# Attention stage: score and row-maximum PSUM rings regrouped to three banks each with per-head exp, and softmax normalisation split between Vector and GpSimd

A Trainium2 kernel in raw Bass, reviewed for correctness before it was run.

## The reference

~~~python
import numpy as np
import jax
import jax.numpy as jnp
def _softmax(x, axis=-1):
    return jax.nn.softmax(x, axis=axis)
def _gelu(x):
    return jax.nn.gelu(x, approximate=True)
def _silu(x):
    return jax.nn.silu(x)
def _sigmoid(x):
    return jax.nn.sigmoid(x)
def _layernorm(x, axis=-1, eps=1e-05):
    m = jnp.mean(x, axis=axis, keepdims=True)
    v = jnp.var(x, axis=axis, keepdims=True)
    return (x - m) / jnp.sqrt(v + eps)
def _scatter_add(tgt, idx, src, axis=0):
    return tgt.at[idx].add(src)
def _segment_sum(src, seg, n):
    return jax.ops.segment_sum(src, seg, n)
kernel_name = 'mk_prb_d1_jaxref_r4_622d3a'
def setup_inputs(seed: int=0):
    np.random.seed(seed)
    _w = jnp.asarray
    def _L0_attn_setup():
        import jax, jax.numpy as jnp
        import numpy as np
        N_HEAD = 16
        N_KV = 4
        N_EMBD = 512
        HEAD_DIM = N_EMBD // N_HEAD
        GROUP = N_HEAD // N_KV
        key = jax.random.key(seed)
        ks = jax.random.split(key, 5)
        B, S = (2, 512)
        scale = 0.02
        return {'x': jax.random.normal(ks[0], (B, S, N_EMBD), dtype=jnp.float32), 'Wq': jax.random.normal(ks[1], (N_EMBD, N_EMBD), dtype=jnp.float32) * scale, 'Wk': jax.random.normal(ks[2], (N_EMBD, N_EMBD // GROUP), dtype=jnp.float32) * scale, 'Wv': jax.random.normal(ks[3], (N_EMBD, N_EMBD // GROUP), dtype=jnp.float32) * scale, 'Wo': jax.random.normal(ks[4], (N_EMBD, N_EMBD), dtype=jnp.float32) * scale}
    _L0_attn_in = _L0_attn_setup()
    def _L0_ffn_setup():
        import jax, jax.numpy as jnp
        import numpy as np
        B, S, H = (1, 256, 512)
        I = 352
        E = 32
        K = 6
        G = 8
        TG = 3
        NSH = 2
        SCALE = 16.0
        C = 96
        def _moe_forward(x3, gate_w, w_gate_up, w_down, ws_gate_up, ws_down):
            b, s, h = x3.shape
            x = x3.reshape(-1, h)
            T = x.shape[0]
            logits = x @ gate_w.T
            grouped = logits.reshape(T, G, E // G)
            group_scores = jnp.max(grouped, axis=-1)
            _, group_idx = jax.lax.top_k(group_scores, TG)
            group_keep = jnp.zeros((T, G), bool).at[jnp.arange(T)[:, None], group_idx].set(True)
            masked = jnp.where(group_keep[..., None], grouped, 0.0)
            scores = masked.reshape(T, E)
            probs = jax.nn.softmax(scores.astype(jnp.float32), axis=-1)
            topk_w, topk_idx = jax.lax.top_k(probs, K)
            topk_w = topk_w * SCALE
            flat_e = topk_idx.reshape(-1)
            tok_idx = jnp.repeat(jnp.arange(T), K)
            oh = jax.nn.one_hot(flat_e, E, dtype=jnp.int32)
            pos = jnp.take_along_axis(jnp.cumsum(oh, axis=0) - 1, flat_e[:, None], axis=1)[:, 0]
            valid = pos < C
            slot = jnp.where(valid, flat_e * C + pos, E * C)
            buf = jnp.zeros((E * C + 1, h), x.dtype).at[slot].set(x[tok_idx])
            xb = buf[:E * C].reshape(E, C, h)
            gu = jnp.einsum('ech,ehf->ecf', xb, w_gate_up)
            g, u = jnp.split(gu, 2, axis=-1)
            act = jax.nn.silu(g) * u
            yb = jnp.einsum('eci,eih->ech', act, w_down)
            yflat = jnp.concatenate([yb.reshape(E * C, h), jnp.zeros((1, h), yb.dtype)], axis=0)
            y_pairs = yflat[slot].reshape(T, K, h)
            out = jnp.einsum('tk,tkh->th', topk_w.astype(x.dtype), y_pairs)
            gu_s = x @ ws_gate_up
            gs, us = jnp.split(gu_s, 2, axis=-1)
            out = out + jax.nn.silu(gs) * us @ ws_down
            return out.reshape(b, s, h)
        key = jax.random.key(seed)
        ks = jax.random.split(key, 6)
        s = 0.02
        return {'hidden_states': jax.random.normal(ks[0], (B, S, H), jnp.float32), 'gate_w': jax.random.normal(ks[1], (E, H), jnp.float32) * s, 'w_gate_up': jax.random.normal(ks[2], (E, H, 2 * I), jnp.float32) * s, 'w_down': jax.random.normal(ks[3], (E, I, H), jnp.float32) * s, 'ws_gate_up': jax.random.normal(ks[4], (H, 2 * I * NSH), jnp.float32) * s, 'ws_down': jax.random.normal(ks[5], (I * NSH, H), jnp.float32) * s}
    _L0_ffn_in = _L0_ffn_setup()
    _d = {'L0_attn_x': _L0_attn_in['x'], 'L0_attn_Wq': _L0_attn_in['Wq'], 'L0_attn_Wk': _L0_attn_in['Wk'], 'L0_attn_Wv': _L0_attn_in['Wv'], 'L0_attn_Wo': _L0_attn_in['Wo'], 'L0_ffn_gate_w': _L0_ffn_in['gate_w'], 'L0_ffn_w_gate_up': _L0_ffn_in['w_gate_up'], 'L0_ffn_w_down': _L0_ffn_in['w_down'], 'L0_ffn_ws_gate_up': _L0_ffn_in['ws_gate_up'], 'L0_ffn_ws_down': _L0_ffn_in['ws_down']}
    _x0 = _d['L0_attn_x']
    _d['L0_attn_x'] = jax.random.normal(jax.random.fold_in(jax.random.key(seed), 1), (4, 2048, 512), dtype=_x0.dtype)
    del _x0
    return _d
def reference(L0_attn_x, L0_attn_Wq, L0_attn_Wk, L0_attn_Wv, L0_attn_Wo, L0_ffn_gate_w, L0_ffn_w_gate_up, L0_ffn_w_down, L0_ffn_ws_gate_up, L0_ffn_ws_down):
    def _L0_attn_ref(x, Wq, Wk, Wv, Wo):
        import jax, jax.numpy as jnp
        import numpy as np
        N_HEAD = 16
        N_KV = 4
        N_EMBD = 512
        HEAD_DIM = N_EMBD // N_HEAD
        GROUP = N_HEAD // N_KV
        B, S, _ = x.shape
        scale = HEAD_DIM ** (-0.5)
        q = (x @ Wq).reshape(B, S, N_KV, GROUP, HEAD_DIM)
        k = (x @ Wk).reshape(B, S, N_KV, HEAD_DIM)
        v = (x @ Wv).reshape(B, S, N_KV, HEAD_DIM)
        scores = jnp.einsum('bqkgd,bskd->bkgqs', q, k) * scale
        causal = jnp.triu(jnp.ones((S, S), dtype=bool), k=1)
        scores = jnp.where(causal, jnp.finfo(scores.dtype).min, scores)
        attn = jax.nn.softmax(scores, axis=-1)
        out = jnp.einsum('bkgqs,bskd->bqkgd', attn, v)
        out = out.reshape(B, S, N_EMBD)
        return out @ Wo
    def _L0_ffn_ref(hidden_states, gate_w, w_gate_up, w_down, ws_gate_up, ws_down):
        import jax, jax.numpy as jnp
        import numpy as np
        B, S, H = (1, 256, 512)
        I = 352
        E = 32
        K = 6
        G = 8
        TG = 3
        NSH = 2
        SCALE = 16.0
        C = 96
        def _moe_forward(x3, gate_w, w_gate_up, w_down, ws_gate_up, ws_down):
            b, s, h = x3.shape
            x = x3.reshape(-1, h)
            T = x.shape[0]
            logits = x @ gate_w.T
            grouped = logits.reshape(T, G, E // G)
            group_scores = jnp.max(grouped, axis=-1)
            _, group_idx = jax.lax.top_k(group_scores, TG)
            group_keep = jnp.zeros((T, G), bool).at[jnp.arange(T)[:, None], group_idx].set(True)
            masked = jnp.where(group_keep[..., None], grouped, 0.0)
            scores = masked.reshape(T, E)
            probs = jax.nn.softmax(scores.astype(jnp.float32), axis=-1)
            topk_w, topk_idx = jax.lax.top_k(probs, K)
            topk_w = topk_w * SCALE
            flat_e = topk_idx.reshape(-1)
            tok_idx = jnp.repeat(jnp.arange(T), K)
            oh = jax.nn.one_hot(flat_e, E, dtype=jnp.int32)
            pos = jnp.take_along_axis(jnp.cumsum(oh, axis=0) - 1, flat_e[:, None], axis=1)[:, 0]
            valid = pos < C
            slot = jnp.where(valid, flat_e * C + pos, E * C)
            buf = jnp.zeros((E * C + 1, h), x.dtype).at[slot].set(x[tok_idx])
            xb = buf[:E * C].reshape(E, C, h)
            gu = jnp.einsum('ech,ehf->ecf', xb, w_gate_up)
            g, u = jnp.split(gu, 2, axis=-1)
            act = jax.nn.silu(g) * u
            yb = jnp.einsum('eci,eih->ech', act, w_down)
            yflat = jnp.concatenate([yb.reshape(E * C, h), jnp.zeros((1, h), yb.dtype)], axis=0)
            y_pairs = yflat[slot].reshape(T, K, h)
            out = jnp.einsum('tk,tkh->th', topk_w.astype(x.dtype), y_pairs)
            gu_s = x @ ws_gate_up
            gs, us = jnp.split(gu_s, 2, axis=-1)
            out = out + jax.nn.silu(gs) * us @ ws_down
            return out.reshape(b, s, h)
        return _moe_forward(hidden_states, gate_w, w_gate_up, w_down, ws_gate_up, ws_down)
    x = L0_attn_x
    xn = _layernorm(x, axis=-1)
    x = x + _L0_attn_ref(xn, L0_attn_Wq, L0_attn_Wk, L0_attn_Wv, L0_attn_Wo) + _L0_ffn_ref(xn, L0_ffn_gate_w, L0_ffn_w_gate_up, L0_ffn_w_down, L0_ffn_ws_gate_up, L0_ffn_ws_down)
    return x
_drawn_inputs = setup_inputs
def setup_inputs(seed=0):
    import zlib
    import numpy as np
    out = dict(_drawn_inputs(seed))
    spreads = {}
    factors = {'L0_attn_Wq': 8.0,
     'L0_attn_Wk': 8.0,
     'L0_attn_Wv': 4.237,
     'L0_attn_Wo': 4.354,
     'L0_ffn_gate_w': 5.536,
     'L0_ffn_w_gate_up': 4.155,
     'L0_ffn_w_down': 4.193,
     'L0_ffn_ws_gate_up': 3.367,
     'L0_ffn_ws_down': 3.372}
    for name, (base, spread) in spreads.items():
        noise = np.random.default_rng([zlib.crc32(name.encode()), seed]).standard_normal(out[name].shape)
        drawn = base * np.exp(spread * noise) if base else spread * noise
        out[name] = jnp.asarray(drawn.astype(out[name].dtype))
    for name, factor in factors.items():
        out[name] = (out[name] * factor).astype(out[name].dtype)
    return out
~~~

## The kernel before

This version passed the check below.

Parts that the change does not touch are left out, as marked.

~~~python
from contextlib import ExitStack
import concourse.bass as bass
from concourse import mybir
ALU = mybir.AluOpType
ACT = mybir.ActivationFunctionType
AX = mybir.AxisListType
F32 = mybir.dt.float32
F32R = mybir.dt.float32r
BF16 = mybir.dt.bfloat16
U32 = mybir.dt.uint32
ds = bass.ds
P = 128
B, S, D = 4, 2048, 512
T = B * S
NH, NKV, HD = 16, 4, 32
GROUP = NH // NKV
KC = D // P
CH = 512
NT = CH // P
NC = T // CH
JC = S // CH
SCALE = HD ** -0.5
EPS = 1e-5
E, TOPK, NG, TG, CAP, I = 32, 6, 8, 3, 96, 352
GE = E // NG
ROUTE_SCALE = 16.0
ISH = 2 * I
FM = (ISH + P - 1) // P
FT = ISH - (FM - 1) * P
NOSLOT = 100000.0
IC = (I + P - 1) // P
IT = I - (IC - 1) * P
NKT = S // P
BG = B * NKV
NEG = -1.0e30
C_Q, C_K, C_V, C_G = 0, D, D + P, D + 2 * P
C_GU = C_G + E
WCOL = C_GU + 2 * ISH
def stage_a(nc, t, dbg=None):
    ctx = ExitStack()
    with ctx:
        def sb(name, shape, dt=F32):
            return ctx.enter_context(nc.sbuf_tensor(name, shape, dt))
        def ps(name, shape):
            return ctx.enter_context(nc.psum_tensor(name, shape, F32))
        def sem(name):
            return ctx.enter_context(nc.semaphore(name))
# ... lines 48 to 105 left out
        ACCB = 3
# ... lines 107 to 154 left out
        NACC = NKV + 3 + 2 * FM - 1
        FIRST_F = NKV + 3
# ... lines 157 to 163 left out
        NPC = len(pieces)
# ... lines 165 to 185 left out
        def _(sp):
            sp.dma_start(ident[:], t["ident"]).then_inc(cst_in, 16)
            sp.dma_start(uppf[:], t["upper"]).then_inc(cst_in, 16)
            sp.dma_start(cst[:], t["cst"]).then_inc(cst_in, 16)
# ... lines 190 to 236 left out
        @block.gpsimd
        def _(pool):
            pool.wait_ge(tab_init, 48)
            with pool.Fori(0, NC) as c:
                pool.wait_ge(slots_done, c + 1)
                pool.sem_inc(pool_pass, 1)
                for i in range(NT):
                    for k in range(TOPK):
# ... lines 245 to 247 left out
                        ).then_inc(tab_out, 16)
                pool.wait_ge(tab_out, c * (16 * NT * TOPK) + 16 * NT * TOPK)
                pool.sem_inc(pool_pass, 1)
            pool.wait_ge(tab_out, NC * (16 * NT * TOPK))
        @block.scalar
        def _(act):
# ... lines 254 to 257 left out
            for n in range(NPC):
                act.wait_ge(w_in[n % 2], 16 * (n // 2 + 1))
                nc.scalar.activation(pieces[n][1], staged(n), ACT.Copy).then_inc(w_hi_done, 1)
            def xhi(c):
                for k in range(KC):
                    act.wait_ge(xt_done, c * KC + k + 1)
                    nc.scalar.activation(x_hi[:, k, :], xtp[:, k % 2, :], ACT.Copy).then_inc(xhi_done, 1)
            def body(c, nxt):
                act.wait_ge(qkv_out, c * 80)
                for i in range(NKV + 1):
                    act.wait_ge(acc_done, c * NACC + i + 1)
                    nc.scalar.activation(qk_hi[:, i, :], acc[:, i % ACCB, :], ACT.Copy).then_inc(qhi_done, 1)
                act.wait_ge(acc_done, c * NACC + NKV + 2)
                nc.scalar.activation(v_f[:], acc[:, (NKV + 1) % ACCB, :], ACT.Copy).then_inc(v_done, 1)
                act.wait_ge(acc_done, c * NACC + NKV + 3)
                nc.scalar.activation(l_f[:], acc[0:E, (NKV + 2) % ACCB, :], ACT.Copy).then_inc(l_done, 1)
                act.wait_ge(vt_psum, c + 1)
                nc.scalar.activation(v_t[:].rearrange("p t d -> p (t d)"), smp[:], ACT.Copy).then_inc(vt_done, 1)
                act.wait_ge(shf_done, c + 1)
                nc.scalar.activation(pe_[:], shf[:], ACT.Exp).then_inc(pexp_done, 1)
                if nxt:
                    deviation(c + 1)
                for m in range(FM):
# ... lines 281 to 286 left out
                    act.wait_ge(glu_done, c * FM + m + 1 + FM)
                    nc.scalar.activation(h_hi[0:rows, m, :], h_sb[0:rows, :], ACT.Copy).then_inc(hhi_done, 1)
                if nxt:
                    act.wait_ge(acc_done, c * NACC + NACC)
# ... lines 291 to 297 left out
        def _(dve):
            N_CHAIN = 20
# ... lines 300 to 304 left out
            V = nc.vector
# ... lines 306 to 313 left out
            dve.wait_ge(cst_in, 48)
            V.tensor_copy(before[:], uppf[:]).then_inc(init_v, 1)
            V.tensor_copy(tokf[:], tok0).then_inc(init_v, 1)
            dve.wait_ge(init_v, 6)
# ... lines 318 to 332 left out
            def ln_inverse(c):
                dve.wait_ge(dev_done, c + 1)
                V.reciprocal(rstd[:], dev[:]).then_inc(rstd_done, 1)
                dve.wait_ge(rstd_done, c * 5 + 1)
                V.tensor_tensor(nwt[:], var[:], rstd[:], ALU.mult).then_inc(rstd_done, 1)
                dve.wait_ge(rstd_done, c * 5 + 2)
                V.tensor_tensor(nwt[:], nwt[:], rstd[:], ALU.mult).then_inc(rstd_done, 1)
                dve.wait_ge(rstd_done, c * 5 + 3)
                V.tensor_scalar(nwt[:], nwt[:], -0.5, 1.5, ALU.mult, ALU.add).then_inc(rstd_done, 1)
                dve.wait_ge(rstd_done, c * 5 + 4)
                V.tensor_tensor(rstd[:], rstd[:], nwt[:], ALU.mult).then_inc(rstd_done, 1)
            def ln_scale(c):
                dve.wait_ge(rstd_done, c * 5 + 5)
# ... lines 346 to 348 left out
                for i in range(NT):
                    V.tensor_scalar(xn[:, i, :], x_sb[:, i, :], mv[:, i, 0:1], rstd[:, i:i + 1],
                                    ALU.subtract, ALU.mult).then_inc(ln_done, 1)
            def xlo(c):
                for k in range(KC):
# ... lines 354 to 365 left out
            def body(c, nxt):
# ... lines 367 to 414 left out
                def glu(m):
# ... lines 416 to 427 left out
                    dve.wait_ge(hlo_done, c * FM + m)
                    V.tensor_tensor(h_sb[0:rows, :], sil[0:rows, :], up, ALU.mult).then_inc(glu_done, 1)
                    dve.wait_ge(hhi_done, c * FM + m + 1)
                    V.tensor_tensor(h_lo[0:rows, m, :], h_sb[0:rows, :], h_hi[0:rows, m, :].bitcast(F32),
# ... lines 432 to 470 left out
        def _(pe):
            M = nc.tensor.matmul
# ... lines 473 to 554 left out
def stage_m(nc, t):
    ctx = ExitStack()
    with ctx:
        def sb(name, shape, dt=F32):
            return ctx.enter_context(nc.sbuf_tensor(name, shape, dt))
        def ps(name, shape):
            return ctx.enter_context(nc.psum_tensor(name, shape, F32))
        def sem(name):
            return ctx.enter_context(nc.semaphore(name))
# ... lines 564 to 605 left out
        def _(sp):
            sp.dma_start(ident[:], t["ident"]).then_inc(id_in, 16)
            load(sp, 0, 0)
            load(sp, 1, 1)
# ... lines 610 to 616 left out
        @block.gpsimd
        def _(pool):
            def gather(i, p):
                pool.wait_ge(tok_in[p], 16 * i + 16)
                pool.sem_inc(pool_pass, 1)
                pool.wait_ge(xt_done, 2 * i + p)
                pool.sem_inc(pool_pass, 1)
                nc.gpsimd.indirect_dma_start(xb[p][:], None, t["xn"],
                                             bass.IndirectOffsetOnAxis(ap=ids[p][:, 0:1], axis=0),
                                             bounds_check=T + CAP - 1, oob_is_err=True).then_inc(x_in, 16)
            def scatter(i, p):
                pool.wait_ge(y_done, 2 * i + p + 1)
                pool.sem_inc(pool_pass, 1)
                if not (isinstance(i, int) and i == 0 and p == 0):
                    pool.wait_ge(y_out, 32 * i + 16 * p)
                    pool.sem_inc(pool_pass, 1)
                nc.gpsimd.indirect_dma_start(t["base"], bass.IndirectOffsetOnAxis(ap=ids[p][:, 0:1], axis=0),
# ... lines 634 to 644 left out
            body(E // 2 - 1, False)
            pool.wait_ge(y_out, 16 * E)
        @block.scalar
        def _(act):
            def rows(n, p):
                act.wait_ge(xt_done, n + 1)
                nc.scalar.activation(xbt[p][:].rearrange("p k s -> p (k s)"), xtps[:, 0:KC * CAP],
                                     ACT.Copy).then_inc(xt_read, 1)
            rows(0, 0)
            def body(i, nxt):
                for p in range(2):
# ... lines 656 to 661 left out
                    nc.scalar.activation(hidt[p][:, 0:IC - 1, :].rearrange("p k s -> p (k s)"),
                                         htps[:, 0:(IC - 1) * CAP], ACT.Copy)
                    nc.scalar.activation(hidt[p][0:IT, IC - 1, :], htps[0:IT, (IC - 1) * CAP:IC * CAP],
                                         ACT.Copy).then_inc(ht_read, 1)
            with act.Fori(0, E // 2 - 1) as i:
                body(i, True)
            body(E // 2 - 1, False)
        @block.vector
        def _(dve):
            with dve.Fori(0, E // 2) as i:
                for p in range(2):
                    n = 2 * i + p
                    dve.wait_ge(sil_done, n + 1)
                    nc.vector.tensor_tensor(hid[p][:], sil[p][:], ups[p][0:CAP, 0:I], ALU.mult).then_inc(hid_done, 1)
                    dve.wait_ge(dn_done, n + 1)
                    nc.vector.tensor_scalar(ysb[p][:], yps[p][0:CAP, :], ids[p][:, 1:2].bitcast(F32), None,
                                            ALU.mult).then_inc(y_done, 1)
        @block.tensor
        def _(pe):
            M, TR = nc.tensor.matmul, nc.tensor.transpose
            def rows(n, p):
                pe.wait_ge(x_in, 16 * n + 16)
                for k in range(KC):
                    last = TR(xtps[:, k * CAP:(k + 1) * CAP], xb[p][:, k * P:(k + 1) * P], ident[0:CAP, 0:CAP])
                last.then_inc(xt_done, 1)
            def body(i, nxt):
                for p in range(2):
                    n = 2 * i + p
                    pe.wait_ge(w_in[p], 48 * i + 48)
                    pe.wait_ge(xt_read, n + 1)
                    if not (isinstance(i, int) and i == 0):
                        pe.wait_ge(hid_done, 2 * i + p - 1 if p else 2 * i)
                    for a, bank in ((0, gps[p]), (I, ups[p])):
                        for k in range(KC):
                            last = M(bank[0:CAP, 0:I], xbt[p][:, k, :], wgu[p][:, k, a:a + I],
                                     start=(k == 0), stop=(k == KC - 1))
                    last.then_inc(gu_done, 1)
                    if p == 0 or nxt:
                        rows(n + 1, 1 - p)
                    pe.wait_ge(hid_done, n + 1)
                    for k in range(IC):
                        w = P if k < IC - 1 else IT
                        last = TR(htps[0:w, k * CAP:(k + 1) * CAP], hid[p][:, k * P:k * P + w],
                                  ident[0:CAP, 0:CAP])
                    last.then_inc(ht_done, 1)
                    pe.wait_ge(ht_read, n + 1)
                    for k in range(IC):
                        w = P if k < IC - 1 else IT
                        last = M(yps[p][0:CAP, :], hidt[p][0:w, k, :], wdn[p][0:w, k, :],
                                 start=(k == 0), stop=(k == IC - 1))
                    last.then_inc(dn_done, 1)
            pe.wait_ge(id_in, 16)
            rows(0, 0)
            with pe.Fori(0, E // 2 - 1) as i:
                body(i, True)
            body(E // 2 - 1, False)
def stage_b(nc, t):
    ctx = ExitStack()
    with ctx:
        def sb(name, shape, dt=F32):
            return ctx.enter_context(nc.sbuf_tensor(name, shape, dt))
        def ps(name, shape):
            return ctx.enter_context(nc.psum_tensor(name, shape, F32))
        def sem(name):
            return ctx.enter_context(nc.semaphore(name))
        def two(name, shape, dt=F32):
            return [sb(f"{name}{p}", shape, dt) for p in range(2)]
        LAG = 2
        RP = 16
        R3 = 3 * HD
        qst = two("qst", [P, GROUP, S], F32R)
        kst = two("kst", [P, S], F32R)
        vst = two("vst", [P, NKT, HD])
        prb = sb("prb", [P, RP, 2, CH])
        psum2 = [two(f"psum2{g}", [P, 2, CH]) for g in range(2)]
        mx = sb("mx", [P, GROUP * NKT, JC])
        neg = sb("neg", [P, GROUP * NKT])
        negt = sb("negt", [GROUP * NKT, P], F32R)
        den = sb("den", [P, CH])
        num = sb("num", [P, CH])
        rden = sb("rden", [P, CH])
        att = two("att", [P, CH])
        ident = sb("ident_b", [P, P])
        lowf = sb("lowf", [P, P])
        identb = sb("identb", [P, P], BF16)
        cmask = sb("cmask", [P, P], BF16)
        ones = sb("ones_b", [P, HD])
        sps = ps("sps", [P, 2, 2, CH])
        mps = ps("mps", [P, 2, CH])
        ops = ps("ops", [P, CH])
        dps = ps("dps", [P, CH])
        cst_in = sem("cst_b")
        init_v = sem("init_b")
        qk_in = [[sem(f"qk_in{p}{c}") for c in range(JC)] for p in range(2)]
        v_in = [sem("v_in0"), sem("v_in1")]
        c_in = sem("c_in")
        att_out = sem("att_out")
        s_done = sem("s_done")
        exp_done = sem("exp_done")
        sel_done = sem("sel_done")
        pv_done = sem("pv_done")
        add_done = sem("add_done")
        ones_done = sem("ones_done")
        m_done = sem("m_done")
        mred_done = sem("mred_done")
        neg_done = sem("neg_done")
        c_done = sem("c_done")
        den_done = sem("den_done")
        rden_done = sem("rden_done")
        att_done = sem("att_done")
        pe_pass, sp_pass, pool_pass = (sem(f"{e}_pass_b") for e in ("pe", "sp", "pool"))
        steps = [(j, kt, kt - JC * j) for j in range(JC) for kt in range(JC * (j + 1))]
        NK = len(steps)
        NU = 2 * NK
        steps = [(j, kt, r if r >= 0 else -1) for j, kt, r in steps]
        full = [n for n, (j, kt, r) in enumerate(steps) if r < 0 and kt % 2 == 0]
        NGR = len(full)
        diag = [n for n, (j, kt, r) in enumerate(steps) if r >= 0]
        lasts = [n for n, (j, kt, r) in enumerate(steps) if r == 3]
        pieces = []
        for qt in range(NKT):
            for h in range(GROUP):
                n = (qt + 1) * P
                for j in range((n + CH - 1) // CH):
                    k0, w = j * CH, min(CH, n - j * CH)
                    if w == P and j:
                        k0, w = k0 - P, 2 * P
                    d = n - P - k0
                    pieces.append((h, qt, j, k0, max(w, 2 * P), w, d if n - k0 == w else None))
        NM = len(pieces)
        MI = NM + 1
        M1 = 36
        def quota(k):
            return range(min(k, M1) * NM // M1, min(k + 1, M1) * NM // M1)
        MFIN = M1
        block = ctx.enter_context(nc.Block())
        @block.sync
        def _(sp):
            def load_qk(i, p, c):
                b = i // 2
                g = 2 * (i % 2) + p
                cols = slice(c * CH, (c + 1) * CH)
                if isinstance(i, int):
                    qh, ql = t["q_hi"][b, g], t["q_lo"][b, g]
                    kh, kl = (t[n][b, 0, g * HD:(g + 1) * HD, :] for n in ("k_hi", "k_lo"))
                else:
                    qh, ql = (t[n][ds(b, 1), ds(g, 1)].rearrange("o u p s -> (o u p) s") for n in ("q_hi", "q_lo"))
                    kh, kl = (t[n][ds(b, 1), :, ds(g * HD, HD), :].rearrange("o u p s -> (o u p) s") for n in ("k_hi", "k_lo"))
                for r, src in enumerate((qh, qh, ql)):
                    sp.dma_start(qst[p][r * HD:(r + 1) * HD, :, cols].bitcast(F32),
                                 src[:, cols].rearrange("(h d) s -> d h s", d=HD)).then_inc(qk_in[p][c], 16)
                for r, src in enumerate((kh, kl, kh)):
                    sp.dma_start(kst[p][r * HD:(r + 1) * HD, cols].bitcast(F32), src[:, cols]).then_inc(qk_in[p][c], 16)
            def load_v(i, p):
                b = i // 2
                g = 2 * (i % 2) + p
                v = t["v"].rearrange("(b k p) (g d) -> b g p k d", p=P, k=NKT, d=HD)
                v = v[b, g] if isinstance(i, int) else v[ds(b, 1), ds(g, 1)].rearrange("o u p k d -> (o u p) k d")
                sp.dma_start(vst[p][:], v).then_inc(v_in[p], 16)
            def store(i, p, j):
                b = i // 2
                g = 2 * (i % 2) + p
                a = t["att"]
                a = a[b, g] if isinstance(i, int) else a[ds(b, 1), ds(g, 1)].rearrange("o u p s -> (o u p) s")
                bg = 2 * i + p
                sp.wait_ge(att_done, bg * JC + j + 2)
                sp.sem_inc(sp_pass, 1)
                sp.dma_start(a[:, j * CH:(j + 1) * CH], att[j % 2][:]).then_inc(att_out, 16)
                sp.wait_ge(att_out, 16 * (bg * JC + j + 2))
                sp.sem_inc(sp_pass, 1)
            sp.sem_inc(att_out, 16)
            sp.dma_start(ident[:], t["ident"]).then_inc(cst_in, 16)
            sp.dma_start(lowf[:], t["cmask"]).then_inc(cst_in, 16)
            for p in range(2):
                for c in range(JC):
                    load_qk(0, p, c)
                load_v(0, p)
            with sp.Fori(0, BG // 2 - 1) as i:
                for p in range(2):
                    for j in range(JC - 1):
                        store(i, p, j)
                    for c in range(JC):
                        sp.wait_ge(s_done, (2 * i + p) * NU + 2 * (lasts[-2] + 1 + NT * (c + 1)))
                        sp.sem_inc(sp_pass, 1)
                        load_qk(i + 1, p, c)
                    sp.wait_ge(pv_done, (2 * i + p) * NK + NK + 8)
                    sp.sem_inc(sp_pass, 1)
                    load_v(i + 1, p)
                    store(i, p, JC - 1)
            for p in range(2):
                for j in range(JC):
                    store(BG // 2 - 1, p, j)
        @block.gpsimd
        def _(pool):
            def group(bg):
                for k in range(NK):
                    if steps[k][2] >= 0:
                        q0 = steps[k][2] * P
                        for pr in range(2):
                            pool.wait_ge(exp_done, bg * NU + 2 * k + pr + 3)
                            pool.sem_inc(pool_pass, 1)
                            blk = prb[:, (2 * k + pr) % RP, :, q0:q0 + P]
                            nc.gpsimd.affine_select(out=blk, in_=blk, compare_op=ALU.is_ge, fill=0.0, base=0,
                                                    pattern=[[0, 2], [1, P]], channel_multiplier=-1).then_inc(sel_done, 1)
                    for gi, f in enumerate(full):
                        G = bg * NGR + gi
                        if k in (f + 2, f + 3):
                            pr = k - f - 2
                            pool.wait_ge(exp_done, bg * NU + 2 * (f + 1) + pr + 3)
                            pool.sem_inc(pool_pass, 1)
                            pool.wait_ge(ones_done, 2 * G + pr + 1)
                            pool.sem_inc(pool_pass, 1)
                            nc.gpsimd.tensor_tensor(psum2[gi % 2][pr][:], prb[:, (2 * f + pr) % RP],
                                                    prb[:, (2 * (f + 1) + pr) % RP], ALU.add).then_inc(add_done, 1)
            with pool.Fori(0, BG // 2) as i:
                for p in range(2):
                    group(2 * i + p)
        @block.scalar
        def _(act):
            act.sem_inc(exp_done, 2)
            act.sem_inc(den_done, 1)
            act.sem_inc(c_done, 1)
            act.sem_inc(c_in, 16)
            def maxima(bg, p):
                act.wait_ge(m_done, bg * MI + MI)
                act.wait_ge(c_in, 16 * bg + 16)
                nc.scalar.activation(negt[:], mps[0:GROUP * NKT, (MI * p + NM) % 2, 0:P], ACT.Copy).then_inc(c_done, 1)
                act.wait_ge(c_done, bg + 2)
                act.dma_start(qst[p][R3:R3 + 1, :, :].bitcast(F32), negt[:].bitcast(F32)).then_inc(c_in, 16)
            maxima(0, 0)
            def evacuate(bg, j):
                act.wait_ge(pv_done, bg * NK + lasts[j] + 1 + 8)
                act.wait_ge(att_done, bg * JC + j + 1)
                nc.scalar.activation(num[:], ops[:], ACT.Copy)
                nc.scalar.activation(den[:], dps[:], ACT.Copy).then_inc(den_done, 1)
            def group(bg, p, nxt, prev=True):
                for k, (j, kt, r) in enumerate(steps):
                    q0 = max(r, 0) * P
                    if nxt and k == MFIN + 2:
                        maxima(bg + 1, 1 - p)
                    if k - LAG - 1 in lasts:
                        evacuate(bg, lasts.index(k - LAG - 1))
                    if prev and k == LAG:
                        evacuate(bg - 1, JC - 1)
                    act.wait_ge(pv_done, bg * NK + k + 1)
                    for pr in range(2):
                        act.wait_ge(s_done, bg * NU + 2 * k + pr + 1)
                        kk = k - RP // 2
                        gi = [n for n, f in enumerate(full) if f <= kk % NK < f + 2]
                        if gi and (kk >= 0 or prev):
                            G = bg * NGR + gi[0] - (NGR if kk < 0 else 0)
                            if pr == 0:
                                act.wait_ge(add_done, 2 * G + 2)
                        nc.scalar.activation(prb[:, (2 * k + pr) % RP, :, q0:CH], sps[:, pr, :, q0:CH],
                                             ACT.Exp, scale=SCALE).then_inc(exp_done, 1)
                if not nxt:
                    evacuate(bg, JC - 1)
            group(0, 0, True, prev=False)
            with act.Fori(0, BG // 2 - 1) as i:
                group(2 * i + 1, 1, True)
                group(2 * i + 2, 0, True)
            group(BG - 1, 1, False)
        @block.vector
        def _(dve):
            V = nc.vector
            V.memset(mx[:], -3.0e38).then_inc(init_v, 1)
            V.memset(ones[:], 1.0).then_inc(init_v, 1)
            for p in range(2):
                V.memset(kst[p][R3:R3 + 1, :].bitcast(F32), 1.0).then_inc(init_v, 1)
            dve.wait_ge(cst_in, 32)
            V.tensor_copy(identb[:], ident[:]).then_inc(init_v, 1)
            V.tensor_copy(cmask[:], lowf[:]).then_inc(init_v, 1)
            dve.wait_ge(init_v, 6)
            dve.sem_inc(att_done, 1)
            dve.sem_inc(mred_done, 2)
            def reduce(bg, p, n):
                h, qt, j, k0, w, wr, d = pieces[n]
                dve.wait_ge(m_done, bg * MI + n + 1)
                V.tensor_reduce(mx[:, h * NKT + qt, j:j + 1], mps[:, (MI * p + n) % 2, 0:wr], AX.X,
                                ALU.max).then_inc(mred_done, 1)
            def negate(bg):
                dve.wait_ge(mred_done, bg * NM + NM + 2)
                V.tensor_reduce(neg[:], mx[:], AX.X, ALU.max, negate=True).then_inc(neg_done, 1)
            for n in range(NM):
                reduce(0, 0, n)
            negate(0)
            def normalize(bg, j):
                dve.wait_ge(den_done, bg * JC + j + 2)
                V.reciprocal(rden[:], den[:]).then_inc(rden_done, 1)
                dve.wait_ge(rden_done, bg * JC + j + 1)
                dve.wait_ge(att_out, 16 * (bg * JC + j))
                V.tensor_tensor(att[j % 2][:], num[:], rden[:], ALU.mult).then_inc(att_done, 1)
            def group(bg, p, nxt, prev=True):
                for k in range(NK):
                    if nxt:
                        for n in quota(k):
                            reduce(bg + 1, 1 - p, n)
                        if k == MFIN:
                            negate(bg + 1)
                    if k - LAG - 1 in lasts:
                        normalize(bg, lasts.index(k - LAG - 1))
                    if prev and k == LAG:
                        normalize(bg - 1, JC - 1)
                if not nxt:
                    normalize(bg, JC - 1)
            group(0, 0, True, prev=False)
            with dve.Fori(0, BG // 2 - 1) as i:
                group(2 * i + 1, 1, True)
                group(2 * i + 2, 0, True)
            group(BG - 1, 1, False)
        @block.tensor
        def _(pe):
            M, TR = nc.tensor.matmul, nc.tensor.transpose
            def piece(bg, p, n):
                h, qt, j, k0, w, wr, d = pieces[n]
                if h == 0 and j == 0 and qt % NT == 0:
                    c = qt // NT
                    pe.wait_ge(qk_in[p][c], 96 * (bg // 2) + 96)
                if n == 1:
                    pe.wait_ge(c_done, bg + 1)
                else:
                    pe.wait_ge(mred_done, bg * NM + n + 1)
                out = mps[:, (MI * p + n) % 2, :]
                last = M(out[:, 0:w], qst[p][0:R3, h, qt * P:(qt + 1) * P], kst[p][0:R3, k0:k0 + w],
                         start=True, stop=True)
                if d is not None:
                    last = M(out[:, d:d + P], identb[:], cmask[:], start=False, stop=True, skip_group_check=True)
                last.then_inc(m_done, 1)
            def turn(bg, p):
                pe.wait_ge(neg_done, bg + 1)
                pe.sem_inc(pe_pass, 1)
                TR(mps[0:GROUP * NKT, (MI * p + NM) % 2, 0:P], neg[:], ident[:]).then_inc(m_done, 1)
            pe.wait_ge(init_v, 6)
            pe.sem_inc(pv_done, 8)
            pe.sem_inc(ones_done, 4)
            for n in range(NM):
                piece(0, 0, n)
            turn(0, 0)
            def scores(bg, p, k, pr):
                j, kt, r = steps[k]
                q0 = min(max(r, 0) * P, CH - 2 * P)
                pe.wait_ge(exp_done, bg * NU + 2 * k + pr + 1)
                for hh in range(2):
                    last = M(sps[:, pr, hh, q0:CH], kst[p][0:R3 + 1, kt * P:(kt + 1) * P],
                             qst[p][0:R3 + 1, 2 * pr + hh, j * CH + q0:(j + 1) * CH], start=True, stop=True)
                last.then_inc(s_done, 1)
            def output(bg, p, k):
                j, kt, r = steps[k]
                q0 = max(r, 0) * P
                pe.wait_ge(exp_done, bg * NU + 2 * k + 4)
                if r >= 0:
                    pe.wait_ge(sel_done, bg * 2 * len(diag) + 2 * diag.index(k) + 2)
                if kt == 0:
                    pe.wait_ge(den_done, bg * JC + j + 1)
                for h in range(GROUP):
                    last = M(ops[HD * h:HD * (h + 1), q0:CH], vst[p][:, kt, :],
                             prb[:, (2 * k + h // 2) % RP, h % 2, q0:CH], start=(kt == 0), stop=(r == 3),
                             skip_group_check=True)
                if r >= 0:
                    for h in range(GROUP):
                        last = M(dps[HD * h:HD * (h + 1), q0:CH], ones[:],
                                 prb[:, (2 * k + h // 2) % RP, h % 2, q0:CH], start=(kt == 0),
                                 stop=(r == 3), skip_group_check=True)
                last.then_inc(pv_done, 1)
            def pair_sum(bg, gi):
                j, kt, _ = steps[full[gi]]
                if kt == 0:
                    pe.wait_ge(den_done, bg * JC + j + 1)
                for pr in range(2):
                    pe.wait_ge(add_done, 2 * (bg * NGR + gi) + pr + 1)
                    for hh in range(2):
                        h = 2 * pr + hh
                        last = M(dps[HD * h:HD * (h + 1), :], ones[:], psum2[gi % 2][pr][:, hh, :],
                                 start=(kt == 0), stop=False, skip_group_check=True)
                    last.then_inc(ones_done, 1)
            def group(bg, p, nxt, prev=True):
                for k in range(NK):
                    todo = list(quota(k)) if nxt else []
                    for pr in range(2):
                        scores(bg, p, k, pr)
                        for n in todo[pr:pr + 1]:
                            piece(bg + 1, 1 - p, n)
                    for gi, f in enumerate(full):
                        if k == f + LAG + 3:
                            pair_sum(bg, gi)
                    for n in todo[2:3]:
                        piece(bg + 1, 1 - p, n)
                    if k >= LAG:
                        output(bg, p, k - LAG)
                    elif prev:
                        output(bg - 1, 1 - p, NK + k - LAG)
                    for n in todo[3:]:
                        piece(bg + 1, 1 - p, n)
                    if nxt and k == MFIN:
                        turn(bg + 1, 1 - p)
                if not nxt:
                    for k in range(NK - LAG, NK):
                        output(bg, p, k)
            def ready(bg, p):
                pe.wait_ge(v_in[p], 16 * (bg // 2) + 16)
                pe.wait_ge(c_in, 16 * bg + 32)
            ready(0, 0)
            group(0, 0, True, prev=False)
            with pe.Fori(0, BG // 2 - 1) as i:
                for bg, p in ((2 * i + 1, 1), (2 * i + 2, 0)):
                    ready(bg, p)
                    group(bg, p, True)
            ready(BG - 1, 1)
            group(BG - 1, 1, False)
def stage_c(nc, t):
    ctx = ExitStack()
    with ctx:
        def sb(name, shape, dt=F32):
            return ctx.enter_context(nc.sbuf_tensor(name, shape, dt))
        def sem(name):
            return ctx.enter_context(nc.semaphore(name))
# ... lines 1078 to 1086 left out
        ops = ctx.enter_context(nc.psum_tensor("cps", [P, 8, D], F32))
# ... lines 1088 to 1099 left out
        def rows(ap, c):
            v = ap.rearrange("(c t p) d -> c p t d", p=P, t=NT)
            return v[c] if isinstance(c, int) else v[ds(c, 1)].rearrange("o p t d -> (o p) t d")
        def load(sp, c, p):
            a = t["att"]
            if isinstance(c, int):
                a = a[c // JC, :, :, (c % JC) * CH:(c % JC + 1) * CH].rearrange("g p s -> p g s")
            else:
                a = a[ds(c // JC, 1), :, :, ds((c % JC) * CH, CH)].rearrange("o g p s -> (o p) g s")
            sp.dma_start(a_in[p][:], a).then_inc(a_ld[p], 16)
            sp.dma_start(y[p][:], rows(t["base"][0:T, :], c)).then_inc(y_ld[p], 16)
        @block.sync
        def _(sp):
            sp.dma_start(wo[:], t["w_o"].rearrange("(k p) n -> p k n", p=P)).then_inc(w_in, 16)
            load(sp, 0, 0)
            load(sp, 1, 1)
            with sp.Fori(0, NC // 2 - 1) as i:
                for p in range(2):
                    sp.wait_ge(y_st[p], 16 * i + 16)
# ... lines 1119 to 1121 left out
        def _(act):
            act.wait_ge(w_in, 16)
            nc.scalar.activation(wo_hi[:], wo[:], ACT.Copy).then_inc(w_hi, 1)
            with act.Fori(0, NC // 2) as i:
                for p in range(2):
                    c = 2 * i + p
                    act.wait_ge(a_ld[p], 16 * i + 16)
                    act.wait_ge(o_done, 2 * NT * i)
                    nc.scalar.activation(a_hi[p][:], a_in[p][:], ACT.Copy).then_inc(hi_done, 1)
                    act.wait_ge(y_done, c * NT + NT)
                    act.dma_start(rows(t["out"], c), y[p][:]).then_inc(y_st[p], 16)
# ... lines 1133 to 1135 left out
        def _(dve):
            V = nc.vector
            dve.wait_ge(w_hi, 1)
            V.tensor_tensor(wo_lo[:], wo[:], wo_hi[:].bitcast(F32), ALU.subtract).then_inc(w_lo, 1)
            with dve.Fori(0, NC // 2) as i:
                for p in range(2):
                    c = 2 * i + p
# ... lines 1143 to 1163 left out
def host_constants(np):
    tri = np.tril(np.ones((NG, NG), np.float32), -1).reshape(-1)
    row = np.concatenate([np.arange(E), np.arange(E) * CAP, tri]).astype(np.float32)
    cst = np.concatenate([np.tile(row, (P, 1)), (np.arange(P)[:, None] + P * np.arange(NT)[None, :])], 1)
# ... lines 1168 to 1182 left out
def scratch(nc, out, dbg=()):
    def dram(name, shape, dt):
        return nc.dram_tensor(name, shape, dt, **({"kind": "ExternalOutput"} if name in dbg else {})).ap()
# ... lines 1186 to 1189 left out
def kernel(**inputs):
# ... lines 1191 to 1195 left out
    for name, a in {**host_layout(_np, inputs), **host_constants(_np)}.items():
        arrays[f"in_{name}"] = a
        t[name] = nc.dram_tensor(f"in_{name}", a.shape, mybir.dt.from_np(a.dtype), kind="ExternalInput").ap()
    t["out"] = nc.dram_tensor("out", [T, D], F32, kind="ExternalOutput").ap()
# ... lines 1200 to 1207 left out
~~~

## The change

The change gives both the score ring `sps` and the row-maximum ring `mps` three single-bank slots, so each head's score matmul and exp can run as its own unit and the maxima get one more buffer. Reciprocals are cut into four 128-column parts spread over four steps, so they do not hold up the maximum reductions on the Vector engine. The final multiply by the reciprocal moves to GpSimd, which now owns `att_done`. The negated maximum now counts on `mred_done` in place of its own semaphore.

~~~diff
--- before.py
+++ after.py
@@ -745,10 +745,11 @@
         lowf = sb("lowf", [P, P])
         identb = sb("identb", [P, P], BF16)
         cmask = sb("cmask", [P, P], BF16)
         ones = sb("ones_b", [P, HD])
-        sps = ps("sps", [P, 2, 2, CH])
-        mps = ps("mps", [P, 2, CH])
+        R = 3
+        sps = ps("sps", [P, R, CH])
+        mps = ps("mps", [P, R, CH])
         ops = ps("ops", [P, CH])
         dps = ps("dps", [P, CH])
         cst_in = sem("cst_b")
         init_v = sem("init_b")
@@ -763,17 +764,16 @@
         add_done = sem("add_done")
         ones_done = sem("ones_done")
         m_done = sem("m_done")
         mred_done = sem("mred_done")
-        neg_done = sem("neg_done")
         c_done = sem("c_done")
         den_done = sem("den_done")
         rden_done = sem("rden_done")
         att_done = sem("att_done")
         pe_pass, sp_pass, pool_pass = (sem(f"{e}_pass_b") for e in ("pe", "sp", "pool"))
         steps = [(j, kt, kt - JC * j) for j in range(JC) for kt in range(JC * (j + 1))]
         NK = len(steps)
-        NU = 2 * NK
+        NU = GROUP * NK
         steps = [(j, kt, r if r >= 0 else -1) for j, kt, r in steps]
         full = [n for n, (j, kt, r) in enumerate(steps) if r < 0 and kt % 2 == 0]
         NGR = len(full)
         diag = [n for n, (j, kt, r) in enumerate(steps) if r >= 0]
@@ -840,9 +840,9 @@
                 for p in range(2):
                     for j in range(JC - 1):
                         store(i, p, j)
                     for c in range(JC):
-                        sp.wait_ge(s_done, (2 * i + p) * NU + 2 * (lasts[-2] + 1 + NT * (c + 1)))
+                        sp.wait_ge(s_done, (2 * i + p) * NU + GROUP * (lasts[-2] + 1 + NT * (c + 1)))
                         sp.sem_inc(sp_pass, 1)
                         load_qk(i + 1, p, c)
                     sp.wait_ge(pv_done, (2 * i + p) * NK + NK + 8)
                     sp.sem_inc(sp_pass, 1)
@@ -852,41 +852,55 @@
                 for j in range(JC):
                     store(BG // 2 - 1, p, j)
         @block.gpsimd
         def _(pool):
-            def group(bg):
+            def normalize(bg, j):
+                pool.wait_ge(rden_done, NT * (bg * JC + j + 1))
+                pool.sem_inc(pool_pass, 1)
+                pool.wait_ge(att_out, 16 * (bg * JC + j))
+                pool.sem_inc(pool_pass, 1)
+                nc.gpsimd.tensor_tensor(att[j % 2][:], num[:], rden[:], ALU.mult).then_inc(att_done, 1)
+            def group(bg, prev):
                 for k in range(NK):
+                    if k - LAG - NT - 1 in lasts:
+                        normalize(bg, lasts.index(k - LAG - NT - 1))
+                    if prev and k == LAG + NT:
+                        normalize(bg - 1, JC - 1)
                     if steps[k][2] >= 0:
                         q0 = steps[k][2] * P
                         for pr in range(2):
-                            pool.wait_ge(exp_done, bg * NU + 2 * k + pr + 3)
+                            pool.wait_ge(exp_done, bg * NU + GROUP * k + 2 * pr + 2 + R)
                             pool.sem_inc(pool_pass, 1)
                             blk = prb[:, (2 * k + pr) % RP, :, q0:q0 + P]
                             nc.gpsimd.affine_select(out=blk, in_=blk, compare_op=ALU.is_ge, fill=0.0, base=0,
                                                     pattern=[[0, 2], [1, P]], channel_multiplier=-1).then_inc(sel_done, 1)
                     for gi, f in enumerate(full):
                         G = bg * NGR + gi
                         if k in (f + 2, f + 3):
                             pr = k - f - 2
-                            pool.wait_ge(exp_done, bg * NU + 2 * (f + 1) + pr + 3)
+                            pool.wait_ge(exp_done, bg * NU + GROUP * (f + 1) + 2 * pr + 2 + R)
                             pool.sem_inc(pool_pass, 1)
                             pool.wait_ge(ones_done, 2 * G + pr + 1)
                             pool.sem_inc(pool_pass, 1)
                             nc.gpsimd.tensor_tensor(psum2[gi % 2][pr][:], prb[:, (2 * f + pr) % RP],
                                                     prb[:, (2 * (f + 1) + pr) % RP], ALU.add).then_inc(add_done, 1)
-            with pool.Fori(0, BG // 2) as i:
-                for p in range(2):
-                    group(2 * i + p)
+            pool.sem_inc(att_done, 1)
+            group(0, False)
+            with pool.Fori(0, BG // 2 - 1) as i:
+                group(2 * i + 1, True)
+                group(2 * i + 2, True)
+            group(BG - 1, True)
+            normalize(BG - 1, JC - 1)
         @block.scalar
         def _(act):
-            act.sem_inc(exp_done, 2)
+            act.sem_inc(exp_done, R)
             act.sem_inc(den_done, 1)
             act.sem_inc(c_done, 1)
             act.sem_inc(c_in, 16)
             def maxima(bg, p):
                 act.wait_ge(m_done, bg * MI + MI)
                 act.wait_ge(c_in, 16 * bg + 16)
-                nc.scalar.activation(negt[:], mps[0:GROUP * NKT, (MI * p + NM) % 2, 0:P], ACT.Copy).then_inc(c_done, 1)
+                nc.scalar.activation(negt[:], mps[0:GROUP * NKT, NM % R, 0:P], ACT.Copy).then_inc(c_done, 1)
                 act.wait_ge(c_done, bg + 2)
                 act.dma_start(qst[p][R3:R3 + 1, :, :].bitcast(F32), negt[:].bitcast(F32)).then_inc(c_in, 16)
             maxima(0, 0)
             def evacuate(bg, j):
@@ -903,18 +917,16 @@
                         evacuate(bg, lasts.index(k - LAG - 1))
                     if prev and k == LAG:
                         evacuate(bg - 1, JC - 1)
                     act.wait_ge(pv_done, bg * NK + k + 1)
-                    for pr in range(2):
-                        act.wait_ge(s_done, bg * NU + 2 * k + pr + 1)
-                        kk = k - RP // 2
-                        gi = [n for n, f in enumerate(full) if f <= kk % NK < f + 2]
-                        if gi and (kk >= 0 or prev):
-                            G = bg * NGR + gi[0] - (NGR if kk < 0 else 0)
-                            if pr == 0:
-                                act.wait_ge(add_done, 2 * G + 2)
-                        nc.scalar.activation(prb[:, (2 * k + pr) % RP, :, q0:CH], sps[:, pr, :, q0:CH],
-                                             ACT.Exp, scale=SCALE).then_inc(exp_done, 1)
+                    kk = k - RP // 2
+                    gi = [n for n, f in enumerate(full) if f <= kk % NK < f + 2]
+                    if gi and (kk >= 0 or prev):
+                        act.wait_ge(add_done, 2 * (bg * NGR + gi[0] - (NGR if kk < 0 else 0)) + 2)
+                    for h in range(GROUP):
+                        act.wait_ge(s_done, bg * NU + GROUP * k + h + 1)
+                        nc.scalar.activation(prb[:, (2 * k + h // 2) % RP, h % 2, q0:CH],
+                                             sps[:, (GROUP * k + h) % R, q0:CH], ACT.Exp, scale=SCALE).then_inc(exp_done, 1)
                 if not nxt:
                     evacuate(bg, JC - 1)
             group(0, 0, True, prev=False)
             with act.Fori(0, BG // 2 - 1) as i:
@@ -931,40 +943,41 @@
             dve.wait_ge(cst_in, 32)
             V.tensor_copy(identb[:], ident[:]).then_inc(init_v, 1)
             V.tensor_copy(cmask[:], lowf[:]).then_inc(init_v, 1)
             dve.wait_ge(init_v, 6)
-            dve.sem_inc(att_done, 1)
-            dve.sem_inc(mred_done, 2)
+            dve.sem_inc(mred_done, R)
             def reduce(bg, p, n):
                 h, qt, j, k0, w, wr, d = pieces[n]
                 dve.wait_ge(m_done, bg * MI + n + 1)
-                V.tensor_reduce(mx[:, h * NKT + qt, j:j + 1], mps[:, (MI * p + n) % 2, 0:wr], AX.X,
+                V.tensor_reduce(mx[:, h * NKT + qt, j:j + 1], mps[:, n % R, 0:wr], AX.X,
                                 ALU.max).then_inc(mred_done, 1)
             def negate(bg):
-                dve.wait_ge(mred_done, bg * NM + NM + 2)
-                V.tensor_reduce(neg[:], mx[:], AX.X, ALU.max, negate=True).then_inc(neg_done, 1)
+                dve.wait_ge(mred_done, bg * MI + NM + R)
+                V.tensor_reduce(neg[:], mx[:], AX.X, ALU.max, negate=True).then_inc(mred_done, 1)
             for n in range(NM):
                 reduce(0, 0, n)
             negate(0)
-            def normalize(bg, j):
-                dve.wait_ge(den_done, bg * JC + j + 2)
-                V.reciprocal(rden[:], den[:]).then_inc(rden_done, 1)
-                dve.wait_ge(rden_done, bg * JC + j + 1)
-                dve.wait_ge(att_out, 16 * (bg * JC + j))
-                V.tensor_tensor(att[j % 2][:], num[:], rden[:], ALU.mult).then_inc(att_done, 1)
+            def invert(bg, j, part):
+                if part == 0:
+                    dve.wait_ge(den_done, bg * JC + j + 2)
+                    dve.wait_ge(att_done, bg * JC + j + 1)
+                cols = slice(part * P, (part + 1) * P)
+                V.reciprocal(rden[:, cols], den[:, cols]).then_inc(rden_done, 1)
             def group(bg, p, nxt, prev=True):
                 for k in range(NK):
                     if nxt:
                         for n in quota(k):
                             reduce(bg + 1, 1 - p, n)
                         if k == MFIN:
                             negate(bg + 1)
-                    if k - LAG - 1 in lasts:
-                        normalize(bg, lasts.index(k - LAG - 1))
-                    if prev and k == LAG:
-                        normalize(bg - 1, JC - 1)
+                    for part in range(NT):
+                        if k - LAG - 1 - part in lasts:
+                            invert(bg, lasts.index(k - LAG - 1 - part), part)
+                        if prev and k == LAG + part:
+                            invert(bg - 1, JC - 1, part)
                 if not nxt:
-                    normalize(bg, JC - 1)
+                    for part in range(NT):
+                        invert(bg, JC - 1, part)
             group(0, 0, True, prev=False)
             with dve.Fori(0, BG // 2 - 1) as i:
                 group(2 * i + 1, 1, True)
                 group(2 * i + 2, 0, True)
@@ -976,40 +989,43 @@
                 h, qt, j, k0, w, wr, d = pieces[n]
                 if h == 0 and j == 0 and qt % NT == 0:
                     c = qt // NT
                     pe.wait_ge(qk_in[p][c], 96 * (bg // 2) + 96)
-                if n == 1:
+                if n < R and n % R == NM % R:
                     pe.wait_ge(c_done, bg + 1)
+                elif n < R:
+                    before = max(m for m in range(NM) if m % R == n)
+                    pe.wait_ge(mred_done, bg * MI + before + 1 - MI + R)
                 else:
-                    pe.wait_ge(mred_done, bg * NM + n + 1)
-                out = mps[:, (MI * p + n) % 2, :]
+                    pe.wait_ge(mred_done, bg * MI + n + 1)
+                out = mps[:, n % R, :]
                 last = M(out[:, 0:w], qst[p][0:R3, h, qt * P:(qt + 1) * P], kst[p][0:R3, k0:k0 + w],
                          start=True, stop=True)
                 if d is not None:
                     last = M(out[:, d:d + P], identb[:], cmask[:], start=False, stop=True, skip_group_check=True)
                 last.then_inc(m_done, 1)
             def turn(bg, p):
-                pe.wait_ge(neg_done, bg + 1)
+                pe.wait_ge(mred_done, bg * MI + MI + R)
                 pe.sem_inc(pe_pass, 1)
-                TR(mps[0:GROUP * NKT, (MI * p + NM) % 2, 0:P], neg[:], ident[:]).then_inc(m_done, 1)
+                TR(mps[0:GROUP * NKT, NM % R, 0:P], neg[:], ident[:]).then_inc(m_done, 1)
             pe.wait_ge(init_v, 6)
             pe.sem_inc(pv_done, 8)
             pe.sem_inc(ones_done, 4)
             for n in range(NM):
                 piece(0, 0, n)
             turn(0, 0)
-            def scores(bg, p, k, pr):
+            def scores(bg, p, k, h):
                 j, kt, r = steps[k]
                 q0 = min(max(r, 0) * P, CH - 2 * P)
-                pe.wait_ge(exp_done, bg * NU + 2 * k + pr + 1)
-                for hh in range(2):
-                    last = M(sps[:, pr, hh, q0:CH], kst[p][0:R3 + 1, kt * P:(kt + 1) * P],
-                             qst[p][0:R3 + 1, 2 * pr + hh, j * CH + q0:(j + 1) * CH], start=True, stop=True)
-                last.then_inc(s_done, 1)
+                u = GROUP * k + h
+                before = u - R if u >= R else max(m for m in range(NU) if m % R == u % R) - NU
+                pe.wait_ge(exp_done, bg * NU + before + 1 + R)
+                M(sps[:, u % R, q0:CH], kst[p][0:R3 + 1, kt * P:(kt + 1) * P],
+                  qst[p][0:R3 + 1, h, j * CH + q0:(j + 1) * CH], start=True, stop=True).then_inc(s_done, 1)
             def output(bg, p, k):
                 j, kt, r = steps[k]
                 q0 = max(r, 0) * P
-                pe.wait_ge(exp_done, bg * NU + 2 * k + 4)
+                pe.wait_ge(exp_done, bg * NU + GROUP * (k + 1) + R)
                 if r >= 0:
                     pe.wait_ge(sel_done, bg * 2 * len(diag) + 2 * diag.index(k) + 2)
                 if kt == 0:
                     pe.wait_ge(den_done, bg * JC + j + 1)
@@ -1036,22 +1052,20 @@
                     last.then_inc(ones_done, 1)
             def group(bg, p, nxt, prev=True):
                 for k in range(NK):
                     todo = list(quota(k)) if nxt else []
-                    for pr in range(2):
-                        scores(bg, p, k, pr)
-                        for n in todo[pr:pr + 1]:
+                    for h in range(GROUP):
+                        scores(bg, p, k, h)
+                        for n in todo[h:h + 1]:
                             piece(bg + 1, 1 - p, n)
                     for gi, f in enumerate(full):
                         if k == f + LAG + 3:
                             pair_sum(bg, gi)
-                    for n in todo[2:3]:
-                        piece(bg + 1, 1 - p, n)
                     if k >= LAG:
                         output(bg, p, k - LAG)
                     elif prev:
                         output(bg - 1, 1 - p, NK + k - LAG)
-                    for n in todo[3:]:
+                    for n in todo[GROUP:]:
                         piece(bg + 1, 1 - p, n)
                     if nxt and k == MFIN:
                         turn(bg + 1, 1 - p)
                 if not nxt:
~~~

## The check

The check is the build for the chip, then a run in the instruction-level simulator with its race detector on. The run must end, and the outputs must be finite and agree with the reference within bounds. The ways it can end:

A. it passes
B. a data race: two accesses to the same memory (SBUF, PSUM or DRAM) that nothing orders, a PSUM bank conflict among them
C. a semaphore race: a wait that different increments can meet, or an increment or clear that is not ordered with a wait and can change what the wait sees
D. deadlock or hang: instructions wait on each other for ever, whether the build finds the cycle, the simulator stops, or the run times out
E. NaN or inf turns up in an output or on the way
F. wrong values: finite, but they differ from the reference by more than the check allows
G. a read of memory that was never written or still holds another tile's data, or an access out of bounds
H. the build refuses the kernel: no space, an operand or instruction that the hardware rules do not allow, or a check of the builder such as low-precision accumulation
I. the chip stops the program with an error

## The review, before the run

Constants: NK=40, NU=160, NM=160, MI=161, R=3, `lasts`=[3,11,23,39], 12 pair groups per bg. Both NU and NM leave remainder 1 modulo 3, so the slot restart at each group boundary is the first risk.

**PSUM space.** `sps` 3 + `mps` 3 + `ops` 1 + `dps` 1 = 8 banks, the whole of PSUM, as before. Each slot is 512 fp32 values, one bank, so neighbouring slots cannot collide.

**`sps` ring.** PE writes slot u%3 and ScalarE reads it.
- For u≥3 the wait is bg·160+u+1. With the initial 3, that means exp u−3 is done.
- At a boundary, slots 0, 1, 2 were last used by units 159, 157, 158, so `before` is −1, −3, −2. The waits are bg·160+3, +1, +2, exactly those exps.
- `s_done` rises by 4 per step; the `GROUP*k+h+1` wait and the SP reload threshold are scaled to match.

**`mps` ring.** `mred_done` now gets 161 increments per bg, all from Vector, plus 3 at the start.
- Pieces n≥3 wait bg·161+n+1, so reduce n−3 is done.
- Piece 0 follows piece 159 and waits bg·161+2. Piece 2 follows 158 and waits bg·161+1.
- Slot 1 was last used by the transpose (160%3=1), so piece 1 waits `c_done` bg+1, after ScalarE's copy.
- `turn` waits bg·161+164, reached only by `negate`. The next bg's reduces wait on `m_done` values beyond the transpose, which orders reuse of `neg` and `mx`.

**`prb`.** ScalarE rewrites a slot eight steps later, after `pv_done` for step k−8 and `add_done` for both pair sums. GpSimd's select waits for exps through 4k+2pr+1, and its pair add through 4(f+1)+2pr+1, so both heads are present. PE's `output` waits for all four heads.

**`num`, `den`, `rden`, `att`.**
- `evacuate` and `invert` part 0 both wait `att_done` ≥ bg·4+j+1, the previous normalisation including the initial 1.
- GpSimd waits `NT * (bg * JC + j + 1)` on `rden_done`, i.e. all four parts. This also proves `den` was read before ScalarE overwrites it.
- `num` is copied before `den` on ScalarE, so `den_done` covers it through Vector.
- `att[j % 2]` waits for the store two back, and SP lets one store finish before the next.
- All three operands of the GpSimd multiply are SBUF fp32. The PSUM page of the Trainium skill bars GpSimd from PSUM, and nothing here breaks that.

**Hang.** The least trusted place is the start of a group.
- ScalarE at step 6 waits in `evacuate(bg,0)` for normalisation (bg−1,3), which GpSimd does at its step 6.
- That needs the reciprocal parts at Vector steps 2 to 5, hence PE's pieces through step 5. These include the fifth piece after `output(3)`.
- PE step 5 needs exp 20 (step 5, head 0) and select 3, both earlier than the blocked point.
- Vector part 0 at step 2 needs `evacuate(bg-1,3)`, which needs output 39, issued at PE step 1. No cycle.
- Inside a group GpSimd normalises at steps 10, 18 and 30 and needs Vector through 9, 17 and 29. The next evacuations are at 14, 26 and the next group's 2.
- GpSimd adds delayed behind these (f=16 at 18/19, f=28 at 30/31) are needed by PE at 21 and 33 and by ScalarE at 24 and 36. There is slack.
- ScalarE's `maxima` at step 38 needs PE's turn at step 36, which needs no later exp.
- SP issues the reloads before it blocks on `store(…, JC-1)`, so pieces for bg+2 are not starved.

**Trips.** GpSimd covers bg 0, then 1 to 14 in the loop, then 15, plus a last normalisation: 64 in all, matching 64 stores and 256 `rden_done` increments. Each changed semaphore has one incrementing engine, and the `att_done` seed moved to GpSimd with its producer. No reference to `neg_done` remains.

**Reads and numerics.** For r=3, scores write columns 256:512 and exp reads 384:512. The arithmetic is unchanged; only engine and grouping differ.

Chances: A 89%, B 3%, C 1%, D 3%, E 0.5%, F 1%, G 0.5%, H 1.5%, I 0.5%.

Forecast: A.

## The result

The version passed the check.

## Why

The version passed. What follows derives from the printed code why it can hold. None of the slips named here was run.

**Score ring across groups.** PE writes `sps[:, u % R, ...]` and ScalarE reads the same slot, with R = 3 and NU = 160. The index u restarts at each bg, and 160 leaves remainder 1, so the plain distance of three does not hold across the boundary. The line `before = u - R if u >= R else max(m for m in range(NU) if m % R == u % R) - NU` finds the real last user: units 159, 157 and 158 for slots 0, 1 and 2. Unit 0 therefore waits for `exp_done` at bg·160+3, which covers the exp of unit 159. With the plain rule bg·160+u+1, unit 0 would have waited only through unit 157, and PE could have overwritten slot 0 while ScalarE read it.

**Maximum ring across groups.** Pieces use `mps[:, n % R, :]`, and the transpose takes slot `NM % R` = 1.
- Piece 1 waits `pe.wait_ge(c_done, bg + 1)`, so ScalarE has copied the transpose. The general wait, bg·161+2, would prove only reduce 159 and not that copy.
- Piece 0 waits bg·161+2, which is reduce 159. The general bg·161+1 would be one short.
- In this code both facts are also proved earlier in PE's order: `turn` waited for the negation of the previous maxima, and `ready` waited on `c_in`, whose DMA follows the copy.

Folding the negation into `mred_done` makes 161 increments per bg, and every changed wait on it uses `bg * MI`, not `bg * NM`. A remaining `bg * NM` would lag one count further per bg.

**Normalisation.** Three engines now share `num`, `den` and `rden`.
- ScalarE's `evacuate` waits for `att_done` at bg·4+j+1 before rewriting `num` and `den`. Vector's `invert` waits for the same count before part 0 rewrites `rden`.
- GpSimd multiplies only after `pool.wait_ge(rden_done, NT * (bg * JC + j + 1))`, so all four parts exist. Without the factor `NT` it could read columns not yet inverted.
- The seed `pool.sem_inc(att_done, 1)` moved along with the producer. Every increment of `att_done` is on one engine.

**Progress.** The tightest point is ScalarE step 6, where `evacuate(bg, 0)` needs the normalisation of (bg−1, 3).
- GpSimd issues that normalisation at its step 6, once Vector has run parts 0 to 3 at steps 2 to 5.
- Vector there needs PE pieces through step 5. Their last score matmul needs exp unit 20, which is ScalarE step 5, head 0.
- PE step 4 also runs `output(2)`, whose select GpSimd issues before its step 6.

Everything demanded comes earlier in each engine's order than what the blocked instruction holds up, so no cycle closes through this wait.

**Consumers of single-head exps.** Selects and pair adds wait for the second head of the pair (`2 * pr + 2 + R`), and `output` waits for all four heads.

**What is not settled.** The only evidence is one pass. It does not show how close any wait came to binding, or whether the version is faster.

## On a chip

The pass shows nothing of speed: whether the three-slot rings and the GpSimd multiply help on a chip is not run. By the SBUF page of the Trainium skill, GpSimd shares an SBUF port pair with VectorE, so the multiply may stall against some Vector instructions. That costs time and is not a matter of ordering.

## The review in hindsight

The forecast was right. The deciding step was to take both remainders modulo 3 and check each slot's true last user at the group boundary. It then walked the start of a group as a chain through ScalarE, GpSimd, Vector and PE.

One detail of that walk is wrong: "These include the fifth piece after `output(3)`." `output(3)` falls in PE step 5, and `quota(5)` is pieces 22 to 25, only four, all issued before `output(3)`. The last step up to 5 with five pieces is step 4 (17 to 21), whose fifth comes after `output(2)`. The real demand is therefore weaker than the review stated, and its conclusion of no cycle stands.

## What to carry to other kernels

When a ring's slot count changes, take the number of uses per outer trip modulo the new count. If the remainder is not zero and slots restart each trip, work out each slot's last user at the boundary and check that the first waits name it, including users of another kind such as a transpose. When a step moves to another engine, move its semaphore seed with it, and check every reader and rewriter of the shared buffers again. Then list what each blocked wait needs and confirm that all of it comes earlier in every engine's order.
